# A change to a kernel

A Trainium2 kernel in raw Bass. Each change is traced through the code before it is run; then its result is given, and at the end why.

## The inputs

The reference program's inputs, by name, type and shape:

~~~text
x: float32 [256, 512]
src: int32 [4096]
dst: int32 [4096]
edge_weight: float32 [4096]
L0_gnn_weight: float32 [512, 512]
L0_gnn_bias: float32 [512]
L0_mix_Wq: float32 [512, 512]
L0_mix_bq: float32 [512]
L0_mix_Wk: float32 [512, 512]
L0_mix_bk: float32 [512]
L0_mix_Wv: float32 [512, 512]
L0_mix_bv: float32 [512]
L0_mix_Wp: float32 [512, 512]
L0_mix_bp: float32 [512]
L0_ffn_r_w1: float32 [512, 128]
L0_ffn_r_b1: float32 [128]
L0_ffn_r_w2: float32 [128, 3]
L0_ffn_r_b2: float32 [3]
L0_ffn_wq0: float32 [512, 512]
L0_ffn_wk0: float32 [512, 512]
L0_ffn_wv0: float32 [512, 512]
L0_ffn_wo0: float32 [512, 512]
L0_ffn_wq1: float32 [512, 512]
L0_ffn_wk1: float32 [512, 256]
L0_ffn_wv1: float32 [512, 256]
L0_ffn_wo1: float32 [512, 512]
L0_ffn_wq2: float32 [512, 512]
L0_ffn_wk2: float32 [512, 64]
L0_ffn_wv2: float32 [512, 64]
L0_ffn_wo2: float32 [512, 512]
L1_gnn_Wm: float32 [512, 256]
L1_gnn_bm: float32 [256]
L1_gnn_W1: float32 [512, 128]
L1_gnn_b1: float32 [128]
L1_gnn_gamma: float32 [128]
L1_gnn_beta: float32 [128]
L1_gnn_W2: float32 [128, 512]
L1_gnn_b2: float32 [512]
L1_mix_Wq: float32 [512, 512]
L1_mix_Wk: float32 [512, 512]
L1_mix_Wv: float32 [512, 512]
L1_mix_Wo: float32 [512, 512]
L1_mix_omega_q: float32 [64, 64]
L1_mix_omega_k: float32 [64, 64]
L1_ffn_router_w1: float32 [128, 512]
L1_ffn_router_b1: float32 [128]
L1_ffn_router_w2: float32 [8, 128]
L1_ffn_router_b2: float32 [8]
L1_ffn_norm_s_w: float32 [512]
L1_ffn_norm_s_b: float32 [512]
L1_ffn_norm_t_w: float32 [512]
L1_ffn_norm_t_b: float32 [512]
L1_ffn_sp_in_w: float32 [4, 1536, 512]
L1_ffn_sp_in_b: float32 [4, 1536]
L1_ffn_sp_out_w: float32 [4, 512, 512]
L1_ffn_sp_out_b: float32 [4, 512]
L1_ffn_tq_w: float32 [4, 512, 512]
L1_ffn_tq_b: float32 [4, 512]
L1_ffn_tk_w: float32 [4, 512, 512]
L1_ffn_tk_b: float32 [4, 512]
L1_ffn_tv_w: float32 [4, 512, 512]
L1_ffn_tv_b: float32 [4, 512]
L1_ffn_tp_w: float32 [4, 512, 512]
L1_ffn_tp_b: float32 [4, 512]
L1_ffn_cross_in_w: float32 [1536, 512]
L1_ffn_cross_in_b: float32 [1536]
L1_ffn_cross_out_w: float32 [512, 512]
L1_ffn_cross_out_b: float32 [512]
L1_ffn_norm_mlp_w: float32 [512]
L1_ffn_norm_mlp_b: float32 [512]
L1_ffn_mlp_w1: float32 [2048, 512]
L1_ffn_mlp_b1: float32 [2048]
L1_ffn_mlp_w2: float32 [512, 2048]
L1_ffn_mlp_b2: float32 [512]
~~~

## The kernel

This version passes the check below. Parts that the changes do not touch are left out, as marked.

~~~python
from contextlib import ExitStack
import numpy as np
import concourse.bass as bass
from concourse import mybir
ALU = mybir.AluOpType
ACT = mybir.ActivationFunctionType
AX = mybir.AxisListType
F32 = mybir.dt.float32
BF16 = mybir.dt.bfloat16
I32 = mybir.dt.int32
F32R = mybir.dt.float32r
P = 128
# ... lines 13 to 15 left out
NT = N // P
DC = D // P
HP = H // 2
HID = 128
E = 4096
EC = E // P
# ... lines 22 to 29 stand in the diff
SCALE = 0.125
MASKED = -1e30
RAW = 12
SPLIT = 4
ROWS = 4
WEIGHTS = (["mix_v", "mix_k", "mix_q", "gnn", "mix_p", "ffn_q", "ffn_k", "ffn_v", "ffn_o", "graph",
# ... lines 36 to 38 left out
STATIC = [w for w in WEIGHTS if w.split("_")[0] not in ("ffn", "sp", "tm")]
PART = {"q": 0, "k": 1, "v": 2, "o": 3}
BIAS_ROWS = ["mix_v", "mix_k", "gnn", "mix_p", "graph_in", "graph_out", "sp_v", "tm_v", "cr_v", "cr_o", "down"]
ROW_BEFORE = {"mix_k": ["mix_v", "mix_k"], "mix_q": ["gnn", "mix_p"], "graph": ["graph_in", "graph_out"],
# ... lines 43 to 54 left out
def meanwhile(a, p):
    jobs = MEANWHILE.get(a, [])
# ... lines 57 to 64 left out
JOBS = (["gateT"] + both("xT0", "mix_v", "mix_k", "mix_q", "gnn") + both("mix.kv") + ["mix.den"]
# ... lines 66 to 81 left out
ROW_DONE = {"mix_k": "mix_k.1", "mix_v": "mix_v.1", "gnn": "mix_p.1", "mix_p": "mix_p.1", "graph_in": "g.hid",
            "graph_out": "g.out.1", "sp_v": "sp_v.1", "tm_v": "tm_v.1", "cr_v": "cr_v.1", "cr_o": "cr_o.1",
            "down": "down.1"}
FIRST_CONSTS, IOTA_CONST, ALL_CONSTS = 3, 4, 16
LOW_ON_VECTOR = [4 * WEIGHTS.index(w) + c for w, cs in (("mix_v", (1, 3)), ("mix_q", (1, 3)), ("ffn_q", (1, 3)),
                                                        ("ffn_k", (1, 3)), ("per_o", (1,)), ("sp_q", (1, 3)),
                                                        ("sp_k", (1, 3))) for c in cs]
LOW_ON_POOL = [k for k in range(4 * len(WEIGHTS)) if k not in LOW_ON_VECTOR]
HIGH = both("xT0", "mix.oT", "xT1", "ffn.oT", "xT2", "g.msg", "per.oT", "sp.oT", "tm.oT", "cr.oT")
LN_IN0, LN_FFN, LN_IN1, LN_GRAPH, LN_X3, LN_Z, LN_MLP = range(7)
def build(nc, x, edges, gate, cols, rows, router_rows, routers, omegas, weights, ffn_w, sp_w, tm_w,
          sp_cols, tm_cols, sp_row, tm_row, out):
    with ExitStack() as ctx:
        def sb(name, shape, dt=F32):
            return ctx.enter_context(nc.sbuf_tensor(name, shape, dt))
        def sem(name):
            return ctx.enter_context(nc.semaphore(name))
# ... lines 99 to 105 left out
        XT = [sb(f"XT{i}", [P, DC, N], F32R) for i in range(2)]
        with ExitStack() as counting:
            hot_odd = counting.enter_context(nc.sbuf_tensor("hot_odd", [P, EG, 4, N], F32R))
# ... lines 109 to 115 left out
        with ExitStack() as early:
# ... lines 117 to 121 left out
            with ExitStack() as counting:
                hot_even = counting.enter_context(nc.sbuf_tensor("hot_even", [P, EG, 4, N], F32R))
# ... lines 124 to 135 left out
        router_w = sb("router_w", [P, 2, DC * HID])
        col = sb("col", [P, NCOLS])
        scol = sb("scol", [P, 3 * DC])
        tcol = sb("tcol", [P, 3 * DC])
        rrow = sb("rrow", [1, 16])
        desc = sb("desc", [1, 4])
# ... lines 142 to 148 stand in the diff
        gmax = sb("gmax", [P, 4])
        bn = sb("bn", [P, NT, 6])
        mv = sb("mv", [P, NT, 2])
        ve = sb("ve", [P, NT])
        rstd = sb("rstd", [P, NT])
        half = sb("half", [P, NT])
# ... lines 155 to 168 left out
        hot = big[:, :].bitcast(BF16).rearrange("p (b c k n) -> p b c k n", b=2, c=EG, k=4)
        hotlo = big2[:, :].bitcast(BF16).rearrange("p (b c n) -> p b c n", b=2, c=EG)
        hot6, hot7 = [b[:, :, :].rearrange("p a n -> p (a n)").bitcast(BF16).rearrange("p (c k n) -> p c k n", c=EG, k=4)
                      for b in (PR, PT)]
        hotlo6, hotlo7 = [b[:, :, :].rearrange("p t n -> p (t n)").bitcast(BF16).rearrange("p (c n) -> p c n", c=EG)
# ... lines 174 to 186 left out
        SP, TM = XT, XT2
# ... lines 188 to 193 left out
        raw_loaded = [sem(f"raw_loaded{i}") for i in range(RAW)]
        high_done = sem("high_done")
        low_done = [sem("low_by_pool"), sem("low_by_vector")]
        high_taken = sem("high_taken")
        full_form = sem("full_form")
        split_high = sem("split_high")
        split_low = sem("split_low")
        q_high, q_low, k_high = sem("q_high"), sem("q_low"), sem("k_high")
        row_loaded = [sem(f"row_loaded{i}") for i in range(ROWS)]
        full = [sem(f"bank_full{i}") for i in range(ROTATING)]
        read = [sem(f"bank_read{i}") for i in range(ROTATING)]
        acc_full, acc_read = sem("acc_full"), sem("acc_read")
        x_loaded = [sem(f"x_loaded{t}") for t in range(NT)]
        edges_loaded, params_loaded = sem("edges_loaded"), sem("params_loaded")
# ... lines 208 to 214 stand in the diff
        ln_var, ln_rstd, ln_out = sem("ln_var"), sem("ln_rstd"), sem("ln_out")
        biases_added, graph_biased = sem("biases_added"), sem("graph_biased")
        deg_ready, dinv_ready = sem("deg_ready"), sem("dinv_ready")
        adj_ready, att_ready = sem("adj_ready"), sem("att_ready")
        phi_in, phi_exp, phi_ready = sem("phi_in"), sem("phi_exp"), sem("phi_ready")
        score_max = sem("score_max")
        logit_max, logit_exp, route_ready = sem("logit_max"), sem("logit_exp"), sem("route_ready")
        out_ready, out_stored = sem("out_ready"), sem("out_stored")
        dve_step = sem("dve_step")
# ... lines 224 to 233 left out
        def quarter(w, c):
            return 4 * WEIGHTS.index(w) + c
        def low_ready(eng, k):
            if k in LOW_ON_VECTOR:
                eng.wait_ge(low_done[1], LOW_ON_VECTOR.index(k) + 1)
            else:
                eng.wait_ge(low_done[0], LOW_ON_POOL.index(k) + 1)
# ... lines 241 to 243 left out
        def high_out(eng, job):
            eng.wait_ge(high_taken, HIGH.index(job) + 1)
        def hots(g):
            if g < DEFERRED:
                return (hot_odd if g % 2 else hot_even), None
            if g < 6:
                return hot[:, g % 2, :, :, :], hotlo[:, g % 2, :, :]
            return (hot6, hotlo6) if g == 6 else (hot7, hotlo7)
# ... lines 252 to 258 left out
        def row(name):
            return rslot[:, BIAS_ROWS.index(name) % ROWS, :]
# ... lines 261 to 264 left out
        def token(t):
            return slice(t * P, (t + 1) * P)
        block = ctx.enter_context(nc.Block())
        @block.sync
        def _(sp):
            for t in range(NT):
                sp.dma_start(X[:, t, :], x[t * P:(t + 1) * P, :]).then_inc(x_loaded[t], 16)
            index = {}
            def load_row(name):
                i = BIAS_ROWS.index(name)
                if i >= ROWS:
                    stored(sp, ROW_DONE[BIAS_ROWS[i - ROWS]])
                if name == "sp_v":
                    src = sp_row[bass.ds(index["sp"], 1), :]
                elif name == "tm_v":
                    src = tm_row[bass.ds(index["tm"], 1), :]
                else:
                    j = STATIC_ROWS.index(name)
                    src = rows[j:j + 1, :]
                sp.dma_start(row(name), src.partition_broadcast(P)).then_inc(row_loaded[i % ROWS], 16)
            def load_weight(w):
                family, part = (w.split("_") + [""])[:2]
# ... lines 287 to 298 left out
            for w in WEIGHTS:
# ... lines 300 to 317 left out
                if w == "mix_p":
                    sp.dma_start(router_w[:, :, :], routers).then_inc(params_loaded, 16)
                    sp.dma_start(rrow[:, :], router_rows).then_inc(params_loaded, 16)
                    sp.wait_ge(consts, ALL_CONSTS)
# ... lines 322 to 330 left out
        def _(pe):
# ... lines 332 to 387 left out
            def both_tiles(w, src):
                pss = [take(f"{w}.{t}") for t in range(NT)]
                for c in range(DC + LAG):
                    if c < DC:
                        pe.wait_ge(high_done, quarter(w, c) + 1)
                        for t in range(NT):
                            mm(pss[t][:, :], src[0][:, c, token(t)], parts(quarter(w, c))[0], start=c == 0, stop=False)
# ... lines 395 to 401 left out
                    for t in range(NT):
                        mm(pss[t][:, :], src[0][:, b, token(t)], low, start=False, stop=False)
                        last = mm(pss[t][:, :], src[1][:, b, token(t)], high, start=False, stop=b == DC - 1)
                        if b == DC - 1:
                            last.then_inc(full_of(f"{w}.{t}"), 1)
            def both_halves(w, src):
                pss = [take(f"{w}.{j}") for j in range(2)]
                def passes(c, w_part, x_part, begin=False):
                    for j in range(2):
                        for f in range(2):
                            last = mm(pss[j][:, f * N:(f + 1) * N],
                                      parts(quarter(w, c))[w_part][:, token(2 * j + f)], src[x_part][:, c, :],
                                      start=begin and f == 0, stop=False, skip_group_check=True)
# ... lines 415 to 448 left out
            def two_chunks(prefix, src, n):
                pss = [take(f"{prefix}.{j}") for j in range(2)]
                for t in range(NT):
                    pe.wait_ge(ln_out, 2 * n + t + 1)
                    for j in range(2):
                        for f in range(2):
                            at = f * N + t * P
                            last = transpose(pss[j][:, at:at + P], src[:, t, token(2 * j + f)], ident[:, :])
                        if t == NT - 1:
                            last.then_inc(full_of(f"{prefix}.{j}"), 1)
            def graph_w(at, n):
# ... lines 460 to 470 stand in the diff
                    for t in range(NT):
                        src = h[:, c, 0, token(t)]
                        mm(acc[t][:, :], src, h[:, c, 1:3, :], start=g == c == 0, stop=False, skip_group_check=True)
# ... lines 474 to 493 stand in the diff
                    last.then_inc(sums_full, 1)
            def linear_sums(name, kphi, first):
                pe.wait_ge(phi_ready, first + 2)
                for i in range(2):
                    ps = take(f"{name}.kv.{i}")
                    for p in range(2):
                        for t in range(NT):
                            last = mm(ps[:, p * (P + 1):(p + 1) * (P + 1)], kphi[:, t, token(2 * i + p)],
                                      V[:, t, 2 * i + p, :], start=t == 0, stop=t == NT - 1)
                    last.then_inc(full_of(f"{name}.kv.{i}"), 1)
            def linear_products(name, qphi, first):
# ... lines 505 to 510 left out
                for t in range(NT):
                    for p in range(HP):
                        at = t * H + 2 * p
                        last = mm(ps[:, at:at + 2], qphi[:, p, token(t)], KS[:, p, :], start=True, stop=True)
                last.then_inc(full_of(f"{name}.den"), 1)
                for t in range(NT):
                    ps = take(f"{name}.num.{t}")
                    for p in range(HP):
                        last = mm(ps[:, token(p)], qphi[:, p, token(t)], KV[:, p, :], start=True, stop=True)
                    last.then_inc(full_of(f"{name}.num.{t}"), 1)
            def heads_to_features(name):
                for t in range(NT):
# ... lines 523 to 525 left out
                    if name in ATTENTIONS:
                        pe.wait_ge(acc_read, 1 + 2 * ATTENTIONS.index(name) + t + 1)
                    else:
                        stored(pe, f"{name}.num.{t}")
                    for c in range(DC):
                        last = transpose(ps[:, token(c)], O[:, t, token(c)], ident[:, :])
                    last.then_inc(full_of(f"{name}.oT.{t}"), 1)
            def router_hidden(n):
# ... lines 534 to 536 left out
                for c in range(DC):
                    last = mm(ps[:, 0:1], router_w[:, n, token(c)], pool_c[:, c:c + 1], start=c == 0, stop=c == DC - 1)
# ... lines 539 to 545 left out
            def attention(name):
                a, causal = ATTENTIONS.index(name), name == "tm"
                def scores(pair):
# ... lines 549 to 559 left out
                    if not causal:
                        for t in range(NT):
                            at, last_tile = slice(t * N, (t + 1) * N), t == NT - 1
                            for q, k in ((0, 0), (0, 1), (1, 0)):
                                for i in range(2):
                                    last = mm(pss[i][:, at], halves_of(QR[q], token(t))[i],
                                              halves_of(KR[k], slice(None))[i], start=t == q == k == 0, stop=q == 1,
                                              skip_group_check=True)
# ... lines 568 to 570 left out
                    for t in range(NT):
                        for i in range(2):
                            mm(pss[i][:, t * N:t * N + (t + 1) * P], halves_of(Q, token(t))[i],
                               halves_of(K, slice(0, (t + 1) * P))[i], start=t == 0, stop=False, skip_group_check=True)
                    for i in range(2):
                        for t in range(NT):
                            last = mm(pss[i][:, t * N + t * P:t * N + (t + 1) * P], ident16[:, :], mask16[:, :],
                                      start=False, stop=True, skip_group_check=True)
                        last.then_inc(full_of(f"{name}.s{pair[i]}"), 1)
                def turn_probs(h):
                    stored(pe, f"{name}.s{h}")
                    ps = take(f"{name}.t{h}")
                    for i, (k, q) in enumerate([(0, 0), (0, 1), (1, 1)] + [(1, 0)] * (not causal)):
                        last = transpose(ps[:, token(i)], PR[:, h % 4, q * N + k * P:q * N + (k + 1) * P], ident[:, :])
                    last.then_inc(full_of(f"{name}.t{h}"), 1)
                def values(h):
# ... lines 587 to 591 left out
                    for t in range(NT):
                        o = acc[t][:, 64 * h:64 * h + 64]
                        first = pt[:, token(t)]
                        last = mm(o, first, V[:, 0, h // 2, lo:lo + 64], start=True, stop=causal and t == 0)
                        if not (causal and t == 0):
                            last = mm(o, pt[:, token(3 - t)], V[:, 1, h // 2, lo:lo + 64], start=False, stop=True)
# ... lines 598 to 619 left out
            pe.wait_ge(consts, FIRST_CONSTS)
# ... lines 621 to 625 left out
            to_features("xT0", XN, LN_IN0)
            for t in range(NT):
                high_out(pe, f"xT0.{t}")
            for _ in both_tiles("mix_v", XT):
                for t in range(NT):
                    stored(pe, f"xT0.{t}")
            edge_group(0)
            for t in range(NT):
                per_token("mix_k", XT, t)
            edge_group(1)
            for j in range(2):
                per_feature("mix_q", XT, j)
            edge_group(2)
            for t in range(NT):
                per_token("gnn", XT, t)
            edge_group(3)
            pe.wait_ge(consts, ALL_CONSTS)
            for t in range(NT):
                stored(pe, f"mix_v.{t}")
# ... lines 645 to 651 stand in the diff
                ps = take(job)
                for t in range(NT):
                    for u in range(NT):
                        last = transpose(ps[:, u * N + t * P:u * N + (t + 1) * P], table[:, t, token(u)], ident[:, :])
                last.then_inc(full_of(job), 1)
            pe.wait_ge(acc_read, 1)
            turn_table("cntT", cnt)
            for t in range(NT):
                per_token("mix_p", OT, t, "mix.oT")
            pe.wait_ge(adj_ready, 1)
            for u in range(NT):
                stored(pe, f"gnn.{u}")
            for t in range(NT):
                ps = take(f"adj.{t}")
# ... lines 666 to 678 stand in the diff
            for j in range(2):
                per_feature("ffn_k", XT, j)
            pe.wait_ge(att_ready, 1)
            turn_table("attT", att)
            for t in range(NT):
                per_token("ffn_v", XT, t)
# ... lines 685 to 692 left out
            for t in range(NT):
                high_out(pe, f"xT2.{t}")
                for c in range(DC):
                    for i, part in enumerate(graph_w(c * N, N)):
                        mm(ps[:, t * N:(t + 1) * N], XT[0][:, c, token(t)], part, start=t == c == i == 0, stop=False,
                           skip_group_check=True)
                stored(pe, f"xT2.{t}")
                for c in range(DC):
                    last = mm(ps[:, t * N:(t + 1) * N], XT[1][:, c, token(t)], graph_w(c * N, N)[0], start=False,
                              stop=c == DC - 1, skip_group_check=True)
                if t == 0:
                    values_0 = take("per_v.0")
                    with_high(values_0, "per_v", XT, 0)
                    turn_tile("xT2", XN, LN_IN1, 1)
                    with_low(values_0, "per_v", XT, 0)
            last.then_inc(full_of("g.feat"), 1)
            for j in range(2):
                per_feature("per_k", XT, j)
            stored(pe, "g.feat")
            stored(pe, "attT")
            for i, table in enumerate((attT, att)):
                ps = take(f"g.msg.{i}")
                for f in range(2):
                    for u in range(NT):
                        last = mm(ps[:, f * N:(f + 1) * N], mfeat[:, u, token(f)], table[:, u, :], start=u == 0,
                                  stop=u == NT - 1)
                last.then_inc(full_of(f"g.msg.{i}"), 1)
            per_token("per_v", XT, 1)
# ... lines 721 to 723 left out
            for t in range(NT):
                for c in range(DC):
                    last = three(ps[:, token(t)], of(msg, slice(None), c, token(t)), graph_w(DC * N + c * HID, HID),
                                 c == 0, c == DC - 1)
            last.then_inc(full_of("g.hid"), 1)
            for j in range(2):
                per_feature("per_q", XT, j)
            pe.wait_ge(ln_out, 2 * LN_GRAPH + 2)
            ps = take("g.zT")
            for t in range(NT):
                last = transpose(ps[:, token(t)], hgr[:, t, :], ident[:, :])
# ... lines 735 to 737 left out
            for job, lhs in (("kf", K), ("kn", ksq)):
                for t in range(NT):
                    ps = take(f"per.{job}.{t}")
                    for p in range(HP):
                        last = mm(ps[:, token(p)], lhs[:, p, token(t)], omega[:, 1, :] if job == "kf" else halves[:, :],
# ... lines 743 to 773 left out
            for _ in both_halves("sp_q", XT):
                pe.wait_ge(split_low, 3)
            for j in range(2):
                per_feature("sp_k", XT, j)
            for t in range(NT):
                per_token("sp_v", XT, t)
# ... lines 780 to 803 left out
            fresh_features("up_0", ["up.0", "up.1"], XT, lambda i: pe.wait_ge(split_high, 9 + i),
                           lambda i: stored(pe, f"xT4.{i}"))
            for j in range(2, FC // 2):
                per_feature(f"up_{j // 2}", XT, j, f"up.{j}")
            for t in range(NT):
                ps = take(f"down.{t}")
                for c in range(FC):
# ... lines 811 to 814 left out
                    last = three(ps[:, :], of(G, slice(None), c, token(t)), parts(quarter("down_0", c)), c == 0,
# ... lines 816 to 818 left out
        def _(dve):
# ... lines 820 to 825 left out
            def row_there(name):
                i = BIAS_ROWS.index(name)
# ... lines 828 to 833 left out
            def ln_apply(n, t, src, dst, width=D):
                dve.wait_ge(ln_rstd, 2 * n + t + 1)
                v.tensor_scalar(dst[:, t, 0:width], src[:, t, 0:width], mv[:, t, 0:1], rstd[:, t:t + 1],
                                ALU.subtract, ALU.mult).then_inc(ln_out, 1)
            def weighted_hots(g, cs=range(EG)):
                hots_free(dve, g)
                h, _ = hots(g)
                for c in cs:
                    e = g * EG + c
# ... lines 843 to 850 stand in the diff
                for c in range(EG):
                    for kind in range(2):
                        last = v.tensor_scalar(h[:, c, kind, :], iota16[:, :], edge_f[:, kind, g * EG + c:g * EG + c + 1],
                                               None, ALU.is_equal)
                last.then_inc(hots_plain, 1)
            def weight_low(w):
                for c in range(DC):
                    k = quarter(w, c)
                    if k in LOW_ON_VECTOR:
                        dve.wait_ge(high_done, k + 1)
                        hi, lo = parts(k)
                        v.tensor_tensor(lo, wraw[:, k % RAW, :], hi.bitcast(F32), ALU.subtract).then_inc(low_done[1], 1)
            def turned_low(prefix, pair, t):
                job = f"{prefix}.{t}"
                high_out(dve, job)
                v.tensor_tensor(pair[1][:, :, token(t)], bank(job)[:, :].rearrange("p (c n) -> p c n", c=DC),
                                pair[0][:, :, token(t)].bitcast(F32), ALU.subtract).then_inc(read_of(job), 1)
# ... lines 868 to 897 left out
            def linear_out(name):
# ... lines 899 to 902 left out
                for t in range(NT):
                    job = f"{name}.num.{t}"
                    filled(dve, job)
                    v.tensor_tensor(by_head(O[:, t, :]), by_head(bank(job)[:, :]),
                                    den[:, t, :].unsqueeze(2).broadcast_to([P, H, 64]), ALU.mult)\
# ... lines 908 to 914 left out
            def route(n, k, groups):
# ... lines 916 to 929 left out
                for i in range(groups):
                    last = v.scalar_tensor_tensor(hit[:, i * k:(i + 1) * k], lg[:, i * k:(i + 1) * k],
                                                  r[:, 26 + i:27 + i], desc[:, 4 - k:4], ALU.is_ge, ALU.mult)
# ... lines 933 to 935 left out
            def spatial_low():
                for j in range(2):
                    job = f"sp_o.{j}"
                    dve.wait_ge(split_high, 5 + j)
                    for f in range(2):
                        c = 2 * j + f
                        last = v.scalar_tensor_tensor(SP[1][:, c, :], bank(job)[:, f * N:(f + 1) * N],
                                                      scol[:, 2 * DC + c:2 * DC + c + 1], SP[0][:, c, :].bitcast(F32),
                                                      ALU.add, ALU.subtract)
                    last.then_inc(read_of(job), 1)
            def attention(name):
                a, causal = ATTENTIONS.index(name), name == "tm"
# ... lines 948 to 967 left out
                for t in range(NT):
                    v.tensor_tensor(by_head(O[:, t, :]), by_head(acc[t][:, :]),
                                    rprob[:, t, :].unsqueeze(2).broadcast_to([P, H, 64]), ALU.mult).then_inc(acc_read, 1)
# ... lines 971 to 975 left out
            def scaled_query(job, j, bias):
                filled(dve, job)
                for f in range(2):
                    last = v.tensor_scalar(Q[:, 2 * j + f, :], bank(job)[:, f * N:(f + 1) * N], bias(2 * j + f), SCALE,
                                           ALU.add, ALU.mult)
                last.then_inc(read_of(job), 1)
            def query_low(name, j):
                dve.wait_ge(q_high, 2 * SPLIT_SCORES.index(name) + j + 1)
                v.tensor_tensor(chunks(QR[1], j), chunks(Q, j), chunks(QR[0], j).bitcast(F32), ALU.subtract)\
                    .then_inc(q_low, 1)
            def key_low(name, j, bias):
                job = f"{name}_k.{j}"
                dve.wait_ge(k_high, 2 * SPLIT_SCORES.index(name) + j + 1)
                for f in range(2):
                    c = 2 * j + f
                    last = v.scalar_tensor_tensor(KR[1][:, c, :], bank(job)[:, f * N:(f + 1) * N], bias(c),
                                                  KR[0][:, c, :].bitcast(F32), ALU.add, ALU.subtract)
                last.then_inc(read_of(job), 1)
            def scale_shift(job, dst, j, w, b):
                filled(dve, job)
                for f in range(2):
                    c = 2 * j + f
                    last = v.tensor_scalar(dst[:, c, :], bank(job)[:, f * N:(f + 1) * N], column(w, c), column(b, c),
                                           ALU.mult, ALU.add)
                return last
            def low_of(pair, whole, j, high):
                dve.wait_ge(split_high, high)
                return v.tensor_tensor(chunks(pair[1], j), whole, chunks(pair[0], j).bitcast(F32), ALU.subtract)
# ... lines 1004 to 1010 stand in the diff
            stored(dve, "gateT")
            v.tensor_scalar(gmax[:, 2:3], gmax[:, 1:2], 0.0, -1.0, ALU.max, ALU.mult).then_inc(gate_neg, 1)
            for t in range(NT):
                dve.wait_ge(x_loaded[t], 16)
                ln_stats(LN_IN0, t, X)
            for t in range(NT):
# ... lines 1017 to 1043 stand in the diff
                job = f"mix_q.{j}"
                filled(dve, job)
                for f in range(2):
                    last = v.tensor_scalar(PR[:, 2 + j, f * N:(f + 1) * N], bank(job)[:, f * N:(f + 1) * N],
# ... lines 1048 to 1061 stand in the diff
            for t in range(NT):
                last = v.tensor_scalar(cnt[:, t, :], acc[t][:, 0:N], 1.0, None, ALU.min)
            last.then_inc(acc_read, 1)
            dve.wait_ge(acc_read, 1)
            for t in range(NT):
                turned_low("mix.oT", OT, t)
# ... lines 1068 to 1072 left out
            for t in range(NT):
                last = v.tensor_tensor(adj[:, t, token(t)], adj[:, t, token(t)], ident[:, :], ALU.add)
# ... lines 1075 to 1077 left out
            for t in range(NT):
                last = v.tensor_scalar(adj[:, t, :], adj[:, t, :], dinv[:, t:t + 1], None, ALU.mult)
            last.then_inc(adj_ready, 1)
            def add_adj(t):
                job = f"adj.{t}"
                filled(dve, job)
                v.scalar_tensor_tensor(X[:, t, :], bank(job)[:, :], dinv[:, t:t + 1], X[:, t, :], ALU.mult, ALU.add)\
# ... lines 1085 to 1100 left out
            for t in range(NT):
                turned_low("xT1", XT, t)
            for w in ("ffn_q", "ffn_k"):
                weight_low(w)
# ... lines 1105 to 1108 left out
            for t in range(NT):
                last = v.tensor_scalar(att[:, t, :], att[:, t, :], rsum[:, t:t + 1], None, ALU.mult)
            last.then_inc(att_ready, 1)
            for j in range(2):
                job = f"ffn_q.{j}"
                dve.wait_ge(q_high, j + 1)
                v.scalar_tensor_tensor(chunks(QR[1], j), by_chunk(job), SCALE, chunks(QR[0], j).bitcast(F32), ALU.mult,
                                       ALU.subtract).then_inc(read_of(job), 1)
            for j in range(2):
                job = f"ffn_k.{j}"
                dve.wait_ge(k_high, j + 1)
                v.tensor_tensor(chunks(KR[1], j), by_chunk(job), chunks(KR[0], j).bitcast(F32), ALU.subtract)\
# ... lines 1121 to 1124 left out
            for t in range(NT):
                turned_low("ffn.oT", OT, t)
            for t in range(NT):
                add_to_x(f"ffn_o.{t}")
                ln_stats(LN_IN1, t, X)
                if t:
                    turned_low("xT2", XT, 0)
# ... lines 1132 to 1166 left out
            def exp_out(u, dst):
                dve.wait_ge(phi_exp, 4 + u + 1)
                v.scalar_tensor_tensor(dst, PT[:, u, :], 1e-8, PR[:, u, :], ALU.max, ALU.mult).then_inc(phi_ready, 1)
# ... lines 1170 to 1207 left out
            for j in range(2):
                low_of(XT, chunks(xsf, j), j, 1 + j).then_inc(split_low, 1)
# ... lines 1210 to 1230 left out
            for t in range(NT):
                turned_low("sp.oT", OT, t)
            attention("tm")
            for t in range(NT):
                turned_low("tm.oT", OT, t)
# ... lines 1236 to 1255 left out
            for t in range(NT):
                turned_low("cr.oT", OT, t)
# ... lines 1258 to 1272 left out
            for j in range(2):
                low_of(XT, chunks(xsf, j), j, 9 + j).then_inc(read_of(f"xT4.{j}"), 1)
            for other in (XN[:, :, :], row_there("down").unsqueeze(1).broadcast_to([P, NT, D])):
                link(v.tensor_tensor(X[:, :, :], X[:, :, :], other, ALU.add))
            for j in range(FC // 2):
                stored(dve, f"up.{j}")
                link(v.tensor_copy(chunks(G[0], j), gf[j % 4]))
                v.tensor_tensor(chunks(G[1], j), gf[j % 4], chunks(G[0], j).bitcast(F32), ALU.subtract)\
# ... lines 1281 to 1286 left out
        def _(act):
            s = nc.scalar
            def round_quarter(k):
                act.wait_ge(raw_loaded[k % RAW], 16 * (k // RAW + 1))
                i, c = divmod(k, 4)
                if c == 0 and i >= SPLIT:
                    filled(act, LAST_JOB[WEIGHTS[i - SPLIT]])
                s.copy(parts(k)[0], wraw[:, k % RAW, :]).then_inc(high_done, 1)
# ... lines 1295 to 1312 stand in the diff
                        e = g * EG + c
                        last = s.activation(o, h[:, c, 1, :], ACT.Copy, scale=ew[:, 1 + i, e:e + 1])
                last.then_inc(hots_scaled, 1)
            def turned_high(prefix, pair, tiles=range(NT)):
                for t in tiles:
# ... lines 1318 to 1321 left out
                    s.copy(pair[0][:, :, token(t)], bank(job)[:, :].rearrange("p (c n) -> p c n", c=DC))\
# ... lines 1323 to 1330 left out
            def attention(name, *meanwhile):
                a, causal = ATTENTIONS.index(name), name == "tm"
                quarters = [quarter(w, c) for w in meanwhile for c in range(DC)]
                for h in range(H):
# ... lines 1335 to 1337 left out
                    for t in range(NT):
                        keys = P if causal and t == 0 else N
                        last = s.activation(PR[:, h % 4, t * N:t * N + keys], bank(f"{name}.s{h}")[:, t * N:t * N + keys],
                                            ACT.Exp, bias=nmax[:, h, t:t + 1], accum_out=psum_[:, h, t:t + 1])
                    last.then_inc(read_of(f"{name}.s{h}"), 1)
                    round_quarter(quarters[h])
            def shifted(job, dst, bias, j, scale=1.0):
                for f in range(2):
                    c = 2 * j + f
                    last = s.activation(dst[:, c, :], bank(job)[:, f * N:(f + 1) * N], ACT.Identity, bias=bias(c),
                                        scale=scale if isinstance(scale, float) else scale(c))
                return last
            def scaled(job, dst, j, square=None):
                filled(act, job)
                flat = lambda ap: ap[:, 2 * j:2 * j + 2, :].rearrange("p c n -> p (c n)")
                last = s.activation(flat(dst), bank(job)[:, :], ACT.Copy, scale=SCALE)
                if square is not None:
                    last = s.activation(flat(square), bank(job)[:, :], ACT.Square, scale=SCALE)
# ... lines 1356 to 1360 left out
            def key_high(name, bias):
                for j in range(2):
                    filled(act, f"{name}_k.{j}")
                    shifted(f"{name}_k.{j}", KR[0], bias, j).then_inc(k_high, 1)
            def take_whole(job, dst, view=lambda ap: ap):
                filled(act, job)
                s.copy(dst, view(bank(job)[:, :])).then_inc(read_of(job), 1)
            act.dma_start(edge_i[:, :, :], edges).then_inc(edges_loaded, 16)
            act.dma_start(ew[:, 0, :], gate).then_inc(edges_loaded, 16)
            act.wait_ge(gate_neg, 1)
# ... lines 1371 to 1398 stand in the diff
            s.activation(hid_c[:, :], bank("r0.hid")[:, 0:1], ACT.Relu, bias=column("r0_b1"), scale=1.0 / N)\
                .then_inc(read_of("r0.hid"), 1)
            act.wait_ge(logit_max, 1)
            s.activation(r[:, 8:8 + K0], r[:, 0:K0], ACT.Exp, bias=r[:, 32:33], accum_out=r[:, 34:35]).then_inc(logit_exp, 1)
            weight_high("ffn_q")
            weight_high("ffn_k")
            act.wait_ge(sums_full, 1)
            for t in range(NT):
                last = s.activation(att[:, t, :], acc[t][:, N:], ACT.Copy, accum_out=rowsum[:, t:t + 1])
            last.then_inc(row_sum, 1)
            weight_high("ffn_v")
            for j in range(2):
                filled(act, f"ffn_q.{j}")
                s.activation(QR[0][:, 2 * j:2 * j + 2, :].rearrange("p c n -> p (c n)"), bank(f"ffn_q.{j}")[:, :], ACT.Copy,
                             scale=SCALE).then_inc(q_high, 1)
# ... lines 1414 to 1418 left out
            weight_high("ffn_o")
            take_whole("ffn_v.0", V[:, 0, :, 0:P], by_pair)
            weight_high("graph")
            attention("ffn", "per_k", "per_v")
            turned_high("ffn.oT", OT)
            turned_high("xT2", XT, [0])
            weight_high("per_q")
            turned_high("xT2", XT, [1])
# ... lines 1427 to 1439 left out
            weight_high("per_o")
            turned_high("per.oT", OT)
            filled(act, "r1.hid")
            s.activation(hid_c[:, :], bank("r1.hid")[:, 0:1], ACT.Gelu, bias=column("r1_b1"),
                         scale=1.0 / N).then_inc(read_of("r1.hid"), 1)
            act.wait_ge(logit_max, 2)
            s.activation(r[:, 8:8 + 2 * K1], r[:, 0:2 * K1], ACT.Exp, bias=r[:, 32:33], accum_out=r[:, 34:35])\
                .then_inc(logit_exp, 1)
            for j in range(2):
# ... lines 1449 to 1451 left out
                shifted(f"xT3.{j}", XT[0], lambda c: column("ns_b", c), j, lambda c: column("ns_w", c))\
                    .then_inc(split_high, 1)
            for w in ("sp_q", "sp_k"):
                weight_high(w)
# ... lines 1456 to 1458 left out
            weight_high("sp_v")
            query_high("sp")
            weight_high("tm_q")
            act.wait_ge(scol_loaded, 16)
            key_high("sp", lambda c: scol[:, DC + c:DC + c + 1])
            weight_high("tm_k")
# ... lines 1465 to 1476 left out
            weight_high("cr_v")
# ... lines 1478 to 1481 left out
            weight_high("cr_o")
            key_high("cr", lambda c: column("cr_bk", c))
            weight_high("up_0")
            attention("cr", "up_1", "up_2")
            turned_high("cr.oT", OT)
            weight_high("up_3")
            for j in range(2):
# ... lines 1489 to 1491 left out
                shifted(f"xT4.{j}", XT[0], lambda c: column("nm_b", c), j, lambda c: column("nm_w", c))\
                    .then_inc(split_high, 1)
            for j in range(FC // 2):
# ... lines 1495 to 1498 left out
                for f in range(2):
                    last = s.activation(gf[j % 4][:, f, :], bank(job)[:, f * N:(f + 1) * N], ACT.Gelu,
                                        bias=column("up_b", 2 * j + f))
                last.then_inc(read_of(job), 1)
                if j % 2:
                    weight_high(f"down_{j // 2}")
        @block.gpsimd
        def _(pool):
            g = nc.gpsimd
            made = [0]
            def make(ins):
                made[0] += 1
                ins.then_inc(consts, 1)
                pool.wait_ge(consts, made[0])
# ... lines 1513 to 1521 left out
            def weight_low(w):
                for c in range(DC):
                    k = quarter(w, c)
                    if k in LOW_ON_POOL:
                        pool.wait_ge(high_done, k + 1)
                        hi, lo = parts(k)
                        g.tensor_tensor(lo, wraw[:, k % RAW, :], hi.bitcast(F32), ALU.subtract).then_inc(low_done[0], 1)
                        low_ready(pool, k)
            def source_hots(n, cs=range(EG)):
                hots_free(pool, n)
                for c in cs:
                    e = n * EG + c
                    g.tensor_scalar(hots(n)[0][:, c, 0, :], iota16[:, :], edge_f[:, 0, e:e + 1], None, ALU.is_equal)\
                        .then_inc(hots_src, 1)
                    pool.wait_ge(hots_src, e + 1)
# ... lines 1537 to 1539 left out
            make(g.iota(iota16[:, :], [[1, N]], base=0, channel_multiplier=0, allow_small_or_imprecise_dtypes=True))
            assert made[0] == IOTA_CONST
            pool.wait_ge(dst_ready, 1)
            source_hots(0, range(2))
            rsqrt(LN_IN0)
            source_hots(0, range(2, EG))
            weight_low("mix_v")
# ... lines 1547 to 1555 stand in the diff
            make(g.affine_select(out=mask16[:, :], in_=mask16[:, :], compare_op=ALU.is_ge, fill=MASKED, base=0,
                                 pattern=[[-1, P]], channel_multiplier=1))
            make(g.memset(V[:, :, :, P:P + 1], 1.0))
            make(g.memset(halves[:, :], 0.0))
            for b in range(2):
                s = slice(64 * b, 64 * b + 64)
                make(g.memset(halves[s, s], 1.0))
            make(g.memset(KV[:, :, :], 0.0))
            make(g.memset(KS[:, :, :], 0.0))
# ... lines 1565 to 1570 stand in the diff
                for t in range(NT):
                    g.tensor_tensor(X[:, t, :], X[:, t, :], row(name), ALU.add).then_inc(biases_added, 1)
                    pool.wait_ge(biases_added, NT * i + t + 1)
            pool.wait_ge(deg_ready, 1)
            g.tensor_tensor(dinv[:, :], deg[:, :], half[:, :], ALU.pow).then_inc(dinv_ready, 1)
            pool.wait_ge(dinv_ready, 1)
            rsqrt(LN_FFN)
            for w in ("ffn_q", "ffn_k", "ffn_v", "ffn_o", "graph", "per_k", "per_v"):
                weight_low(w)
            rsqrt(LN_IN1)
            weight_low("per_q")
            rsqrt(LN_GRAPH)
            slot = BIAS_ROWS.index("graph_out")
# ... lines 1584 to 1589 left out
            weight_low("per_o")
            rsqrt(LN_X3)
            rsqrt(LN_Z)
            for w in ("sp_q", "sp_k", "sp_v", "tm_q", "tm_k", "tm_v", "sp_o", "cr_q", "tm_o", "cr_k", "cr_v", "cr_o",
                      "up_0", "up_1", "up_2"):
                weight_low(w)
            rsqrt(LN_MLP)
            for w in ("up_3", "down_0", "down_1", "down_2", "down_3"):
                weight_low(w)
# ... lines 1599 to 1603 left out
def kernel(**inputs):
# ... lines 1605 to 1611 left out
    static = {"mix_k": i[m0 + "Wk"], "mix_v": i[m0 + "Wv"], "mix_q": i[m0 + "Wq"], "mix_p": i[m0 + "Wp"],
              "gnn": i["L0_gnn_weight"], "per_k": i[m1 + "Wk"], "per_v": i[m1 + "Wv"], "per_q": i[m1 + "Wq"],
# ... lines 1614 to 1623 left out
    arrays = {
        "x": i["x"],
        "edges": np.stack([i["src"].reshape(P, EC), i["dst"].reshape(P, EC)], axis=1),
        "gate": i["edge_weight"].reshape(P, EC),
# ... lines 1628 to 1664 left out
~~~

## The check

Each version is built for the chip and then run in the instruction-level simulator with its race detector on. The run must end, and the outputs must be finite and agree with the reference within bounds. A version can fail by a data race, a semaphore race, a deadlock, NaN or inf, wrong values, a read of memory that it has not written, or a refusal by the build. The simulator fills memory that was never written with NaN and refuses most reads of bytes that still belong to an earlier tile.

## Change 1, to the kernel above

~~~diff
--- before.py
+++ after.py
@@ -22,8 +22,9 @@
 EG = 4
 GROUPS = EC // EG
 DEFERRED = 5
-PLAIN = 4
-SCALED = 5
+PLAIN_ORDER = [4, 6, 7, 5]
+SCALED_ORDER = [6, 7, 5]
+SQUARED = {(0, 1): 0, (1, 1): 1, (2, 1): 2, (2, 0): 3, (3, 1): 4, (3, 0): 5}
 FC = 4 * D // P
 K0, K1 = 3, 4
 EPS = 1e-5
@@ -142,7 +143,7 @@
         iota16 = sb("iota16", [P, N], BF16)
         edge_i = sb("edge_i", [P, 2, EC], I32)
         sq16 = sb("sq16", [P, 2, EG, N], BF16)
-        edge_f = sb("edge_f", [P, 3, EC])
+        edge_f = sb("edge_f", [P, 4, EC])
         ew = sb("ew", [P, 4, EC])
         ew16 = sb("ew16", [P, 2, EC], BF16)
         ewr = sb("ewr", [P, 2, EC], F32R)
@@ -208,7 +209,8 @@
         scol_loaded, tcol_loaded = sem("scol_loaded"), sem("tcol_loaded")
         consts = sem("consts")
         gate_max, gate_neg, gate_exp = sem("gate_max"), sem("gate_neg"), sem("gate_exp")
-        hots_src, hots_dst, hots_weighted = sem("hots_src"), sem("hots_dst"), sem("hots_weighted")
+        hots_src, hots_squared, hots_weighted = sem("hots_src"), sem("hots_squared"), sem("hots_weighted")
+        weight_parts, hots_first = sem("weight_parts"), sem("hots_first")
         hots_plain, hots_scaled = sem("hots_plain"), sem("hots_scaled")
         hots_used, counts_full, sums_full = sem("hots_used"), sem("counts_full"), sem("sums_full")
         dst_ready, sq_ready, row_sum, pool_read = sem("dst_ready"), sem("sq_ready"), sem("row_sum"), sem("pool_read")
@@ -460,11 +462,14 @@
                 i = WEIGHTS.index("graph") % SPLIT
                 return [part[:, i, at // D, at % D:at % D + n] for part in (wh, wl)]
             def edge_group(g):
-                if g < PLAIN:
-                    pe.wait_ge(hots_src, EG * (g + 1))
-                    pe.wait_ge(hots_dst, g + 1)
+                if g in PLAIN_ORDER:
+                    pe.wait_ge(hots_plain, PLAIN_ORDER.index(g) + 1)
                 else:
-                    pe.wait_ge(hots_plain, g - PLAIN + 1)
+                    if (g, 0) not in SQUARED:
+                        pe.wait_ge(hots_src, EG * (g + 1))
+                    pe.wait_ge(hots_squared, max(SQUARED.get((g, kind), 0) for kind in range(2)) + 1)
+                if g == 0:
+                    pe.wait_ge(hots_first, 1)
                 pe.wait_ge(hots_weighted, g + 1)
                 h, _ = hots(g)
                 for c in range(EG):
@@ -474,20 +479,20 @@
                         last = mm(acc[t][:, N:], src, h[:, c, 3, :], start=False, stop=False, skip_group_check=True)
                 last.then_inc(hots_used, 1)
             def edge_counts(g):
-                pe.wait_ge(hots_plain, g - PLAIN + 1)
+                pe.wait_ge(hots_plain, PLAIN_ORDER.index(g) + 1)
                 h, _ = hots(g)
                 for c in range(EG):
                     for t in range(NT):
                         last = mm(acc[t][:, 0:N], h[:, c, 0, token(t)], h[:, c, 1, :], start=False,
-                                  stop=g == GROUPS - 1 and c == EG - 1, skip_group_check=True)
-                if g == GROUPS - 1:
+                                  stop=g == PLAIN_ORDER[-1] and c == EG - 1, skip_group_check=True)
+                if g == PLAIN_ORDER[-1]:
                     last.then_inc(counts_full, 1)
             def edge_sums(g, cs):
-                pe.wait_ge(hots_scaled, g - SCALED + 1)
+                pe.wait_ge(hots_scaled, SCALED_ORDER.index(g) + 1)
                 h, hlo = hots(g)
                 for c in cs:
                     for t in range(NT):
-                        src, end = h[:, c, 0, token(t)], g == GROUPS - 1 and c == EG - 1
+                        src, end = h[:, c, 0, token(t)], g == SCALED_ORDER[-1] and c == EG - 1
                         for part in (h[:, c, 2, :], h[:, c, 3, :], hlo[:, c, :]):
                             last = mm(acc[t][:, N:], src, part, start=False, stop=False, skip_group_check=True)
                 if end:
@@ -645,7 +650,7 @@
             linear_sums("mix", kphi_m, 0)
             edge_group(4)
             linear_products("mix", qphi_m, 0)
-            for g in range(5, GROUPS):
+            for g in PLAIN_ORDER[1:]:
                 edge_counts(g)
             heads_to_features("mix")
             def turn_table(job, table):
@@ -666,13 +671,13 @@
                 for u in range(NT):
                     last = mm(ps[:, :], adj[:, u, token(t)], hg[:, u, :], start=u == 0, stop=u == NT - 1)
                 last.then_inc(full_of(f"adj.{t}"), 1)
-            edge_sums(5, range(EG))
+            edge_sums(6, range(EG))
             to_features("xT1", XN, LN_FFN)
-            edge_sums(6, range(1))
+            edge_sums(7, range(1))
             router_hidden(0)
             router_logits(0)
-            edge_sums(6, range(1, EG))
-            edge_sums(7, range(EG))
+            edge_sums(7, range(1, EG))
+            edge_sums(5, range(EG))
             for _ in both_halves("ffn_q", XT):
                 for t in range(NT):
                     stored(pe, f"xT1.{t}")
@@ -843,8 +848,7 @@
                     for i in range(2):
                         last = v.tensor_scalar(h[:, c, 2 + i, :], iota16[:, :], edge_f[:, 1, e:e + 1],
                                                ewr[:, i, e:e + 1].bitcast(F32), ALU.is_equal, ALU.mult)
-                if c == EG - 1:
-                    last.then_inc(hots_weighted, 1)
+                last.then_inc(hots_weighted, 1)
             def plain_hots(g):
                 hots_free(dve, g)
                 h, _ = hots(g)
@@ -1004,7 +1008,7 @@
             dve.wait_ge(edges_loaded, 32)
             v.tensor_reduce(gmax[:, 0:1], ew[:, 0, :], AX.X, ALU.max).then_inc(gate_max, 1)
             v.tensor_copy(edge_f[:, 0:2, :], edge_i[:, :, :])
-            v.tensor_scalar(edge_f[:, 2, :], edge_i[:, 1, :], -1.0, None, ALU.mult).then_inc(dst_ready, 1)
+            v.tensor_scalar(edge_f[:, 2:4, :], edge_i[:, :, :], -1.0, None, ALU.mult).then_inc(dst_ready, 1)
             dve.wait_ge(dst_ready, 1)
             filled(dve, "gateT")
             v.tensor_reduce(gmax[:, 1:2], bank("gateT")[:, 0:P], AX.X, ALU.max).then_inc(read_of("gateT"), 1)
@@ -1017,27 +1021,27 @@
                 ln_apply(LN_IN0, t, X, XN)
             dve.wait_ge(gate_exp, 1)
             link(v.tensor_copy(ewr[:, 0, :], ew[:, 1, :]))
-            v.tensor_tensor(ewr[:, 1, :], ew[:, 1, :], ewr[:, 0, :].bitcast(F32), ALU.subtract)
+            v.tensor_tensor(ewr[:, 1, :], ew[:, 1, :], ewr[:, 0, :].bitcast(F32), ALU.subtract).then_inc(weight_parts, 1)
+            dve.wait_ge(consts, IOTA_CONST)
+            weighted_hots(0, range(2))
+            for t in range(NT):
+                turned_low("xT0", XT, t)
+            weight_low("mix_v")
             link(v.tensor_copy(ew16[:, 0, :], ew[:, 1, :]))
             link(v.tensor_tensor(ew[:, 2, :], ew[:, 1, :], ew16[:, 0, :], ALU.subtract))
             link(v.tensor_copy(ew16[:, 1, :], ew[:, 2, :]))
             link(v.tensor_tensor(ew[:, 3, :], ew[:, 2, :], ew16[:, 1, :], ALU.subtract))
-            dve.wait_ge(consts, IOTA_CONST)
-            weighted_hots(0, range(2))
-            for t in range(NT):
-                turned_low("xT0", XT, t)
-            weight_low("mix_v")
-            weighted_hots(0, range(2, EG))
+            weighted_hots(1)
             for t in range(NT):
                 value_row(t, "mix_v")
-            weighted_hots(1)
             weight_low("mix_q")
+            weighted_hots(2)
             for t in range(NT):
                 job = f"mix_k.{t}"
                 filled(dve, job)
                 v.tensor_tensor(PR[:, t, :], bank(job)[:, :], row_there("mix_k"), ALU.add).then_inc(read_of(job), 1)
                 elu_in(t, job)
-            weighted_hots(2)
+            weighted_hots(3)
             for t in range(NT):
                 elu_out(t, kphi_m[:, t, :])
             for j in range(2):
@@ -1048,14 +1052,13 @@
                                            column("mix_bq", 2 * j + f), None, ALU.add)
                 last.then_inc(read_of(job), 1)
                 elu_in(2 + j, job)
-            weighted_hots(3)
+            plain_hots(4)
             for j in range(2):
                 elu_out(2 + j, qphi_m[:, 2 * j:2 * j + 2, :].rearrange("p c n -> p (c n)"))
-            plain_hots(4)
             weighted_hots(4)
             dve.wait_ge(consts, ALL_CONSTS)
             diagonals("mix")
-            for g in range(PLAIN + 1, GROUPS):
+            for g in PLAIN_ORDER[1:]:
                 plain_hots(g)
             linear_out("mix")
             dve.wait_ge(counts_full, 1)
@@ -1295,18 +1298,30 @@
             def weight_high(w):
                 for c in range(DC):
                     round_quarter(quarter(w, c))
-            def target_hots(g):
-                if g >= 2:
-                    act.wait_ge(hots_dst, g - 1)
+            def squared_hots(g, kind):
+                u = SQUARED[g, kind]
+                if u >= 2:
+                    act.wait_ge(hots_squared, u - 1)
                 for c in range(EG):
                     e = g * EG + c
-                    last = s.activation(sq16[:, g % 2, c, :], iota16[:, :], ACT.Square, bias=edge_f[:, 2, e:e + 1])
+                    last = s.activation(sq16[:, u % 2, c, :], iota16[:, :], ACT.Square, bias=edge_f[:, 2 + kind, e:e + 1])
                 last.then_inc(sq_ready, 1)
-                act.wait_ge(sq_ready, g + 1)
+                act.wait_ge(sq_ready, u + 1)
                 hots_free(act, g)
-                s.activation(hots(g)[0][:, :, 1, :], sq16[:, g % 2, :, :], ACT.Relu, bias=1.0, scale=-1.0).then_inc(hots_dst, 1)
+                s.activation(hots(g)[0][:, :, kind, :], sq16[:, u % 2, :, :], ACT.Relu, bias=1.0, scale=-1.0)\
+                    .then_inc(hots_squared, 1)
+            def weighted_hots(g, cs):
+                act.wait_ge(hots_squared, SQUARED[g, 1] + 1)
+                act.wait_ge(weight_parts, 1)
+                h, _ = hots(g)
+                for c in cs:
+                    e = g * EG + c
+                    for i in range(2):
+                        last = s.activation(h[:, c, 2 + i, :], h[:, c, 1, :].bitcast(F32), ACT.Copy,
+                                            scale=ewr[:, i, e:e + 1].bitcast(F32))
+                last.then_inc(hots_first, 1)
             def scaled_hots(g):
-                act.wait_ge(hots_plain, g - PLAIN + 1)
+                act.wait_ge(hots_plain, PLAIN_ORDER.index(g) + 1)
                 h, hlo = hots(g)
                 for c in range(EG):
                     for i, o in enumerate((h[:, c, 2, :], h[:, c, 3, :], hlo[:, c, :])):
@@ -1371,28 +1386,31 @@
             s.activation(ew[:, 1, :], ew[:, 0, :], ACT.Exp, bias=gmax[:, 2:3]).then_inc(gate_exp, 1)
             act.wait_ge(consts, IOTA_CONST)
             act.wait_ge(dst_ready, 1)
-            target_hots(0)
+            squared_hots(0, 1)
             for c in range(2):
                 round_quarter(quarter("mix_v", c))
+            weighted_hots(0, range(2, EG))
             turned_high("xT0", XT)
             for c in range(2, 4):
                 round_quarter(quarter("mix_v", c))
             weight_high("mix_k")
-            target_hots(1)
+            squared_hots(1, 1)
             weight_high("mix_q")
+            for kind in (1, 0):
+                squared_hots(2, kind)
+            weight_high("gnn")
             for u in range(2):
                 elu_exp(u)
-            target_hots(2)
-            weight_high("gnn")
+            for kind in (1, 0):
+                squared_hots(3, kind)
             for u in range(2, 4):
                 elu_exp(u)
-            target_hots(3)
             for t in range(NT):
                 take_whole(f"gnn.{t}", hg[:, t, :])
             weight_high("mix_p")
-            scaled_hots(5)
+            scaled_hots(6)
             turned_high("mix.oT", OT)
-            for g in range(6, GROUPS):
+            for g in SCALED_ORDER[1:]:
                 scaled_hots(g)
             turned_high("xT1", XT)
             filled(act, "r0.hid")
@@ -1547,9 +1565,7 @@
             weight_low("mix_k")
             source_hots(1)
             weight_low("mix_q")
-            source_hots(2)
             weight_low("gnn")
-            source_hots(3)
             make(g.iota(desc[:, :], [[-1, 4]], base=4, channel_multiplier=0, allow_small_or_imprecise_dtypes=True))
             diagonal(ident16)
             make(g.memset(mask16[:, :], 0.0))
@@ -1565,6 +1581,7 @@
             make(g.memset(omega[:, :, :], 0.0))
             assert made[0] == ALL_CONSTS
             weight_low("mix_p")
+            pool.wait_ge(hots_plain, len(PLAIN_ORDER))
             for i, name in enumerate(("gnn", "mix_p")):
                 slot = BIAS_ROWS.index(name)
                 pool.wait_ge(row_loaded[slot % ROWS], 16 * (slot // ROWS + 1))
~~~

### Trace

1. Hunks in order.
- Constants: `PLAIN`/`SCALED` become `PLAIN_ORDER` and `SCALED_ORDER`; `SQUARED` numbers six ACT products.
- `edge_f` grows to four planes (EC = 32, so 128 bytes more per partition).
- Semaphores: `hots_dst` goes; `hots_squared`, `weight_parts` and `hots_first` come.
- PE: `edge_group`, `edge_counts` and `edge_sums` take new wait values, with groups deferred in the order 6, 7, 5.
- DVE: `weighted_hots` increments on every call; the negation fills planes 2:4; the `ewr`/`ew16` preparation is split; hot builders move earlier.
- ACT: `squared_hots`, `weighted_hots` and a reordered main sequence.
- Pool: `source_hots(2)` and `source_hots(3)` go; a wait `hots_plain >= 4` comes.

2. Are the `SQUARED` numbers equal to the call order? ACT calls (0,1), (1,1), (2,1), (2,0), (3,1), (3,0), giving u = 0..5, so `sq_ready` reaches u + 1 each time. Slot `sq16[:, u % 2]` is rewritten at u = 2 after `hots_squared >= 1`, and at u = 5 after `hots_squared >= 4`, which is the Relu of u = 3. No product is overwritten early.

3. Waits of `edge_group`. g = 0: `hots_src` 4, `hots_squared` 1, `hots_first` 1, `hots_weighted` 1. g = 1: 8, 2, weighted 2. g = 2: no source wait, squared max(2,3)+1 = 4, weighted 3. g = 3: squared 6, weighted 4. g = 4: plain 1, weighted 5. Pool makes exactly eight `hots_src` increments (two, two, four). DVE calls `weighted_hots` for 0, 1, 2, 3, 4, one increment each. The split of group 0 is DVE chunks 0 and 1, ACT chunks 2 and 3, and each part has its own semaphore. The counts agree.

4. Deferred groups. `hots_plain` 1, 2, 3, 4 stand for 4, 6, 7, 5. `edge_counts` raises `counts_full` at group 5, the last in `PLAIN_ORDER[1:]`. ACT scales 6, then 7, then 5, each waiting on `PLAIN_ORDER.index(g) + 1`. PE sums 6, 7 (c = 0), 7 (c = 1..3), 5, and `end` is true only for g = 5, c = 3, so `sums_full` fires once and last. The tenants behind `hotlo6`, `big` and `hots_free` for these groups are in left-out lines; nothing printed shows a conflict.

5. Can the new order lock? DVE `weighted_hots(2)` and ACT `squared_hots(2, 1)` need, if `hots_free` waits for group g-2, `edge_group(0)`; its inputs come from Pool, ACT and DVE calls that stand earlier. DVE `weighted_hots(3)` and ACT `squared_hots(3, ..)` likewise need `edge_group(1)`, behind `mix_k` on PE. `plain_hots(4)` would need `edge_group(2)`, which follows `mix_q`; ACT reaches `squared_hots(3, ..)` after `elu_exp(0..1)`, whose `elu_in` is before `weighted_hots(3)` on DVE. No cycle appears. Pool's `hots_plain >= 4` comes after ALL_CONSTS has been made, which is what DVE awaits before plain 6, 7, 5.

6. ACT operands of its `weighted_hots`. The source `h[:, c, 1, :]` follows `act.wait_ge(hots_squared, SQUARED[g, 1] + 1)` = 1. The scale `ewr[:, i, e:e + 1]` follows `act.wait_ge(weight_parts, 1)`. That increment hangs on the write of `ewr[:, 1, :]`; the write of plane 0 precedes it under `link`. A per-partition pointer as scale is legal on ScalarE. The bias `edge_f[:, 2 + kind, e:e + 1]` follows `dst_ready`, raised by the instruction that writes both planes 2 and 3. ACT's side is covered.

7. DVE's side of the same bytes. The new sequence is:
`link(v.tensor_copy(ewr[:, 0, :], ew[:, 1, :]))`
`v.tensor_tensor(ewr[:, 1, :], ...).then_inc(weight_parts, 1)`
`dve.wait_ge(consts, IOTA_CONST)`
`weighted_hots(0, range(2))`.
First trip, c = 0, e = 0: i = 0 takes the pointer scalar `ewr[:, 0, 0:1]`, already linked; i = 1 takes `ewr[:, 1, 0:1]`. What orders that read after the `tensor_tensor` write? The only wait printed between them is on `consts`, which Pool alone raises through `make`, independently of this write. `weight_parts` is awaited only on ACT.

8. Does something hidden close it? `hots_free(dve, 0)` is in left-out, unchanged lines, so it cannot name `weight_parts`, a semaphore that first appears in this change. The `ewr[:, 1, :]` write raises no other semaphore, and DVE issues nothing between it and the call, so no other DVE increment can stand for its completion. PE cannot have used group 0 yet either. The semaphore on ACT leads to `hots_first`, which DVE never waits on.

9. In the old code four linked `ew16`/`ew` instructions stood between the write and the hots; a link waits for a later DVE instruction, and with it the earlier write was ordered. Moving those four below `weight_low("mix_v")` removed the ordering that had been got for free.

10. Is a wait needed on one engine? The Trainium skill's VectorE page says the DRAIN does not make a same-engine read-after-write safe: a `[P,1]` value used as the next operation's scalar operand is read stale without a semaphore. It also says one intervening DVE operation removes the staleness on silicon, and here the i = 0 instruction does intervene. That is a measurement of values, and there is no semaphore edge in it. The kernel's own habit is a wait after each such producer (`dve.wait_ge(dst_ready, 1)`, `act.wait_ge(sq_ready, u + 1)`, `pool.wait_ge(consts, made[0])`), consistent with a detector that wants an explicit edge. So the read of `ewr[:, 1, 0:1]` is unordered with its write.

11. The other moved DVE reads. The `ew16` block remains linked internally; its last write, `ew[:, 3, :]`, also carries a link. ACT's `scaled_hots` reads `ew[:, 1 + i, ...]` much later, behind `hots_plain`, raised by later DVE work. `weighted_hots(1)` follows those links, so from there on `ewr[:, 1]` is ordered. Only chunks 0 and 1 of group 0 are exposed.

12. Weighing. Counts, orders and operands elsewhere hold as far as printed. The one fault found is the DVE write of `ewr[:, 1, :]` and its pointer-scalar read in `weighted_hots(0, range(2))`, with nothing between them that waits for completion. It is present on every schedule and met early, before any output. The expectation is that the race detector reports it; the remaining doubt is whether the detector accepts engine order with one instruction between.

Verdict before the run: it fails with a data race (chance of passing: 14 in 100).

### Result

The version failed with a data race.

~~~text
RaceCondition: Single-core race (core 0)
READ(ewr) without proper synchronization with prior op WRITE(ewr) which is DVE instruction #15, but this READ is only synchronized with DVE instructions through #14.
Prior Instruction I-3543 : DVE TensorTensor wait:S[dve_step]>=5 out=[dt.float32r@ewr_set+32:[[64, 128], [1, 32]]] in=[dt.float32@ew_set+32:[[128, 128], [1, 32]], dt.float32@ewr_set:[[64, 128], [1, 32]]] op=AluOpType.subtract  update:S[weight_parts]++1
Current Instruction I-3546 : DVE TensorScalarPtr out=[dt.float32r@hot_even_set+768:[[4096, 128], [1, 256]]] in=[dt.bfloat16@iota16_set:[[256, 128], [1, 256]], dt.float32@edge_f_set+32:[[128, 128], [1, 1]], dt.float32@ewr_set+32:[[64, 128], [1, 1]]] op0=AluOpType.is_equal reverse0=False op1=AluOpType.mult reverse1=False apply_transpose=False is_tensor_scalar_addr=False is_scalar_tensor_tensor=False is_tensor_tensor_scan=False negate_second_output=False 
~~~

## Why change 1 failed

Another version passed the same check. Against the failing version:

~~~diff
--- before.py
+++ after.py
@@ -1022,6 +1022,7 @@
             dve.wait_ge(gate_exp, 1)
             link(v.tensor_copy(ewr[:, 0, :], ew[:, 1, :]))
             v.tensor_tensor(ewr[:, 1, :], ew[:, 1, :], ewr[:, 0, :].bitcast(F32), ALU.subtract).then_inc(weight_parts, 1)
+            dve.wait_ge(weight_parts, 1)
             dve.wait_ge(consts, IOTA_CONST)
             weighted_hots(0, range(2))
             for t in range(NT):
~~~

The DVE instruction `v.tensor_tensor(ewr[:, 1, :], ...).then_inc(weight_parts, 1)` (I-3543, DVE instruction #15) writes the low half of the gate weights. `weighted_hots(0, range(2))` then reads `ewr[:, 1, 0:1]` as a pointer scalar (I-3546, first chunk, i = 1). The only wait printed between them is `dve.wait_ge(consts, IOTA_CONST)`, whose increments come from Pool. The message says the read is synchronized only through #14, the linked copy into `ewr[:, 0, :]`.

In the passing kernel the four linked `ew16`/`ew` instructions stood between this write and the first hots, so the waits on `dve_step` covered it. The change moved them below `weight_low("mix_v")` and gave the write `weight_parts`, which only ACT awaited.

The repair's `dve.wait_ge(weight_parts, 1)` waits for the write's own completion: a cure, not a silencing. The deciding rule is in the message, and the VectorE page agrees: the DRAIN does not make a same-engine read-after-write safe.

Harm on a chip is unclear and not run. That page measured a stale `[P,1]` scalar with no instruction between, and says one intervening DVE op removes it; here the i = 0 `tensor_scalar` intervenes.

The trace in hindsight. The forecast was right, by the right cause. Steps 7 and 8 decided it: the only wait printed between is on `consts`, and no DVE instruction before the call awaits `weight_parts`.

The result settles the doubt left in step 12: for this DVE write and read, the detector does not accept engine order with one instruction between. Step 8 reasoned about `hots_free` in left-out lines, and the message bears it out. Steps 4 and 5 rested partly on unseen `hots_free` and `elu` lines; the passing repaired version supports them in the simulator.

To carry over. When linked DVE instructions are moved away from between a DVE write and a DVE read, check which wait had ordered that write, and that the read still follows a wait that covers the write's completion, or an explicit drain; a semaphore awaited only by another engine does not order it, unless it leads to a semaphore which DVE waits on before the read.
